# A change to a kernel

A Trainium2 kernel in raw Bass. Each change is traced through the code before it is run; then its result is given, and at the end why.

## The inputs

From the reference program:

~~~python
kernel_name = 'mk_seq_postln_d1_jaxref_r8_4d5402'
~~~

The reference program's inputs, by name, type and shape:

~~~text
L0_attn_x: float32 [16, 512, 128]
L0_attn_Win: float32 [772, 128]
L0_attn_conv_w: float32 [512, 4]
L0_attn_conv_b: float32 [512]
L0_attn_dt_bias: float32 [4]
L0_attn_A_log: float32 [4]
L0_attn_D: float32 [4]
L0_attn_norm_w: float32 [256]
L0_attn_Wout: float32 [128, 256]
L0_ffn_centroids: float32 [8, 128]
L0_ffn_W1: float32 [8, 128, 512]
L0_ffn_b1: float32 [8, 512]
L0_ffn_W2: float32 [8, 512, 128]
L0_ffn_b2: float32 [8, 128]
~~~

## The kernel

This version passes the check below. Parts that the changes do not touch are left out, as marked.

~~~python
from contextlib import ExitStack
import concourse.bass as bass
from concourse import mybir
from concourse.alu_op_type import AluOpType as ALU
F32 = mybir.dt.float32
BF16 = mybir.dt.bfloat16
I32 = mybir.dt.int32
U32 = mybir.dt.uint32
ACT = mybir.ActivationFunctionType
AX_X = mybir.AxisListType.X
P = 128
SEQS, TOKS = 16, 512
NC = TOKS // P
H, HD = 4, 64
DI = H * HD
CC = DI // P
# ... lines 17 to 22 left out
OUTW = E + P
GROUP = 4
PADN = 96
# ... lines 26 to 42 left out
G0 = GROUP
Q = 32
# ... lines 45 to 58 left out
        self.use = half + off // 2
    def plus(self, d):
        return Seq(self.half, self.off + d)
def wait(eng, sem, value):
    if not isinstance(value, int) or value > 0:
        eng.wait_ge(sem, value)
def build(nc, t, out):
    ctx = ExitStack()
    with ctx:
# ... lines 68 to 71 left out
        def sem(name):
            return ctx.enter_context(nc.semaphore(name))
# ... lines 74 to 91 left out
        ident = sb("ident", [P, P])
        upto = sb("upto", [P, P])
        after = sb("after", [P, P])
# ... lines 95 to 119 left out
        S = [sb(f"S{i}", [KS, P], BF16) for i in range(2)]
# ... lines 121 to 127 left out
        Gm = sb("Gm", [P, NC, P])
# ... lines 129 to 148 left out
        turned = sb("turned", [P, TOKS])
# ... lines 150 to 185 left out
        land = ([Gm[:, :, :], turned[:, :].rearrange("p (c d) -> p c d", c=NC)]
# ... lines 187 to 192 left out
              + [b2e_mem[:, 2 * k:2 * k + 2, :].rearrange("p k s -> p (k s)") for k in range(2)] + [tail[:, :]])
        yy = [big[:, 2 * i:2 * i + 2, :].rearrange("p k (c d) -> p k c d", c=NC)
              for big in (acc, xc[0]) for i in range(2)]
        fin = [b.rearrange("p (c d) -> p c d", c=NC) for b in (xc[1][:, k, :] for k in range(4))]
        fout = [big[:, k, :].rearrange("p (c d) -> p c d", c=NC) for big in sz for k in range(2)]
        yy_late = [xT[:, 2 * i:2 * i + 2, :].rearrange("p k (c d) -> p k c d", c=NC) for i in range(SEQS - EARLY)]
        fst = [sb(f"fst{n}", [P, NC, 6]) for n in range(SEQS)]
        fmv = [sb(f"fmv{n}", [P, NC, 2]) for n in range(SEQS)]
        fve = [sb(f"fve{n}", [P, NC]) for n in range(SEQS)]
        frs = [sb(f"frs{n}", [P, NC]) for n in range(SEQS)]
        fnb = [sb(f"fnb{n}", [P, NC]) for n in range(SEQS)]
        def expert_rows(n):
            return yy[n % FIN] if n < EARLY else yy_late[n - EARLY]
        def summed(n):
            return fin[n % FIN] if n < EARLY else yy_late[n - EARLY][:, 0]
        def result(n):
            return fout[n % FIN] if n < EARLY else yy_late[n - EARLY][:, 1]
        pj = [bank(f"pj{i}") for i in range(2)]
        pl = [bank(f"pl{i}") for i in range(2)]
        p4 = bank("p4")
        p5 = bank("p5")
        p6 = bank("p6")
        p7 = bank("p7")
        h_bank = (pl[0], pl[1], p5)
        def y_bank(j):
            return (p6, p7)[j % 2]
        w_in = sem("w_in")
        w_early = sem("w_early")
# ... lines 221 to 226 stand in the diff
        const_ready = sem("const_ready")
        const_step = sem("const_step")
        pool_const = sem("pool_const")
        seq_in = [sem(f"seq_in{i}") for i in range(SEQS)]
        xres_in = [sem(f"xres_in{i}") for i in range(2)]
        names_pe = ("xT_psum", "dt_psum", "proj_psum", "z_psum", "sums_psum", "diff_psum", "G_psum",
                    "tr_psum", "B0_psum", "off_psum", "y_psum", "state_psum", "ss_psum", "out_psum",
                    "rank_psum", "S_psum")
        (xT_psum, dt_psum, proj_psum, z_psum, sums_psum, diff_psum, G_psum, tr_psum, B0_psum, off_psum, y_psum,
         state_psum, ss_psum, out_psum, rank_psum, S_psum) = [sem(n) for n in names_pe]
        names_act = ("xT_ready", "abs_done", "ev_ready", "L_ready", "tap0_done", "Btok_ready", "sq_done", "cur_ready", "S_ready",
                     "rowB_ready", "eg_ready", "decays_ready", "xc_ready", "sz_ready",
                     "xD_ready")
        (xT_ready, abs_done, ev_ready, L_ready, tap0_done, Btok_ready, sq_done, cur_ready, S_ready, rowB_ready,
         eg_ready, decays_ready, xc_ready, sz_ready, xD_ready) = [sem(n) for n in names_act]
        names_dve = ("x1_ready", "Gm_ready", "M_ready", "Xdt_ready", "v_ready", "yv_ready", "state_ready",
                     "sp_step", "a_ready", "tap_done", "conv_done", "carried_ready", "ln_step", "ve_ready", "shift_ready",
                     "u_ready", "gate_step", "chosen_ready", "ms_ready", "pos_step", "rank_read",
                     "rows_ready", "parts_ready", "split_step")
        (x1_ready, Gm_ready, M_ready, Xdt_ready, v_ready, yv_ready, state_ready, sp_step, a_ready,
         tap_done, conv_done, carried_ready, ln_step, ve_ready, shift_ready, u_ready, gate_step, chosen_ready,
         ms_ready, pos_step, rank_read, rows_ready, parts_ready, split_step) = [sem(n) for n in names_dve]
        names_pool = ("slot_ready", "place_step", "picks_made", "Xdd_ready", "decayed_ready", "g_ready", "rms_ready", "rstd_ready", "scaled_ready")
        (slot_ready, place_step, picks_made, Xdd_ready, decayed_ready, g_ready, rms_ready, rstd_ready, scaled_ready) = [sem(n) for n in names_pool]
        scattered = [[sem(f"scattered_{'AB'[k]}{i}") for k in range(2)] for i in range(2)]
        table_step = sem("table_step")
        found_ready = sem("found_ready")
        table_out = sem("table_out")
        table_in = sem("table_in")
        spare_in = sem("spare_in")
        pads_known = sem("pads_known")
        pads_in = sem("pads_in")
        xs_in = [sem(f"xs_in{i}") for i in range(RING)]
        rows_out = [sem(f"rows_out{i}") for i in range(RING)]
        names_b = ("sT_psum", "w1e_ready", "h_psum", "hT_ready", "ye_psum", "ye_ready")
        biased = sem("biased")
        fetched = sem("fetched")
        (sT_psum, w1e_ready, h_psum, hT_ready, ye_psum, ye_ready) = [sem(n) for n in names_b]
        fin_out = [sem(f"fin_out{i}") for i in range(FIN)]
        last_half = sem("last_half")
        (moe_sum, fin_step, fve_ready, frs_ready, fnb_ready, fout_ready) = [
            sem(n) for n in ("moe_sum", "fin_step", "fve_ready", "frs_ready", "fnb_ready", "fout_ready")]
        W_EARLY = 6
        W_LOADS = 5
        MOE_W_LOADS = 3
        CONSTS = 5
        def wait_apart(eng, sem, value):
            if not isinstance(value, int):
                value = eng.to_reg(value)
            eng.wait_ge(const_ready, CONSTS)
            eng.wait_ge(sem, value)
        block = ctx.enter_context(nc.Block())
        x_seq = t["x"].rearrange("b (c p) d -> b p c d", p=P)
        out_seq = out.rearrange("b (p c) d -> b p c d", p=P)
        moe_seq = moe_rows.rearrange("(k b p c) d -> b p k c d", k=2, b=SEQS, p=P)
        def tokens(ap, n=H):
            return ap.rearrange("p (c h) -> p c h", h=n)
        def per_head(ap, c):
# ... lines 285 to 290 stand in the diff
            return (p5, c * OUTW) if c + 1 < NC else (p4, 0)
        def x0_bank(n):
            return (p5, 0) if n == 1 else (p4, 2 * P)
        def heads(ap):
            return ap.rearrange("p (h d) -> p h d", h=H)
        def is_last(s, k):
            return isinstance(s.n, int) and s.n > SEQS - 1 - k
        def slots(eng, slot_fn):
            for k in range(-1, SEQS):
                slot_fn(Seq(0, k), 0 <= k < SEQS, k < SEQS - 1, k > 0)
        def table_known(eng, j):
            eng.wait_ge(table_in, 16 if j < FULL else 32)
        def expert_of(eng, j):
            table_known(eng, j)
            return eng.value_load(table[0:1, 2 * j + 1:2 * j + 2], min_val=0, max_val=E - 1)
        def write_pads(eng, experts):
            eng.wait_ge(pads_known, 1)
            for k in experts:
                at = eng.value_load(pad_at[0:1, k:k + 1], min_val=k * REGION, max_val=k * REGION + TOKENS)
                eng.dma_start(sorted_rows[bass.ds(at, P), :], pad_tile[:, :]).then_inc(pads_in, 16)
        @block.sync
        def _(dq):
            for k in range(2):
                dq.dma_start(land[k], x_seq[k]).then_inc(seq_in[k], 16)
            for dst, name in ((w_xbc[:, :], "w_xbc"), (dt_bias[:, :], "dt_bias"), (conv_w[:, :, :], "conv_w")):
                dq.dma_start(dst, t[name]).then_inc(w_early, 16)
            for k in range(2, SEQS):
                dq.dma_start(land[k], x_seq[k]).then_inc(seq_in[k], 16)
            for dst, name in ((w_z[:, :], "w_z"), (skip[:, :], "skip"), (w_out[:, :, E:OUTW], "w_out")):
# ... lines 320 to 398 left out
        def _(pe):
            def project_block(q, k):
                if k == 0:
                    wait(pe, sz_ready, CC * (q.n - 1) + 1)
                else:
                    wait(pe, conv_done, XC * q.n + k - 1)
                pe.matmul(pj[k % 2][:, :], w_xbc[:, k * P:(k + 1) * P], xT[:, q.n, :],
                          start=True, stop=True).then_inc(proj_psum, 1)
            def z_block(q, k):
# ... lines 408 to 411 left out
                pe.matmul((pj[0], p6)[k][:, :], w_z[:, k * P:(k + 1) * P], xT[:, q.n, :],
# ... lines 413 to 415 left out
            def exponents(q, c):
                n = NC * q.n + c
                if c == 0:
                    pe.wait_ge(S_ready, q.n + 1)
                wait(pe, M_ready, n - 1)
                pe.matmul(pl[c % 2][:, :], ident_b[:, :], too_early[:, :].unsqueeze(1).broadcast_to([P, H, P]),
                          start=True, stop=False, skip_group_check=True)
                pe.matmul(pl[c % 2][:, :], S[q.par][:, :], pick_s[:, c, :], start=False, stop=False,
                          skip_group_check=True)
                for h in range(H):
                    mm = pe.matmul(pl[c % 2][:, h * P:(h + 1) * P], pick_t[:, c * H + h, :], S[q.par][:, :],
                                   start=False, stop=True, skip_group_check=True)
                mm.then_inc(diff_psum, 1)
            def enter_x(q):
                pe.wait_ge(seq_in[q], 16)
                wait(pe, xT_ready, q - 2)
                for c in range(NC):
                    mm = pe.transpose(x_bank(q)[:, c * P:(c + 1) * P], land[q][:, c, :], ident[:, :])
                mm.then_inc(xT_psum, 1)
            def steps_of(b):
                pe.wait_ge(xT_ready, GROUP * (b + 1))
                if b == 0:
                    pe.wait_ge(const_step, 3)
                wait(pe, steps_kept, b)
                for g in range(GROUP):
                    mm = pe.matmul(pl[1][Q * g:Q * (g + 1), :], w_dt[:, :], xT[:, GROUP * b + g, :],
                                   start=True, stop=True, skip_group_check=True)
                mm.then_inc(dt_psum, 1)
            def turn_steps(b):
# ... lines 445 to 452 stand in the diff
            def turn_w_out():
                pe.wait_ge(const_step, 4)
                for k in range(CC):
                    mm = pe.transpose(p4[:, (k + 1) * P:(k + 2) * P], w_out[:, k, E:OUTW], ident[:, :])
                mm.then_inc(fold_psum, 1)
            def fold_w_out():
                pe.wait_ge(folded, 1)
                for k in range(CC):
                    mm = pe.matmul(p4[:, 3 * P + k * E:3 * P + (k + 1) * E], turned[:, k * P:(k + 1) * P],
                                   w_dt[:, H:DT], start=True, stop=True)
                mm.then_inc(fold_psum, 1)
            def turn_first_x(q):
                o, at = x0_bank(q.n)
                pe.wait_ge(xc_ready, XC * q.n + CC)
                for k in range(CC):
                    mm = pe.transpose(o[:, at + k * P:at + (k + 1) * P], xc[q.par][:, k, 0:P], ident[:, :])
                mm.then_inc(tr_psum, 1)
            def sums(lo, hi, masks, done):
                for k, mask in enumerate(masks):
                    w = (hi - lo) * NC * H
                    at = k * w if done < 3 else OUTW
                    mm = pe.matmul(p4[:, at:at + w], mask[:, :], vals[:, lo:hi, 1, :],
                                   start=True, stop=True, skip_group_check=True)
                mm.then_inc(sums_psum, 1)
            def enter_all():
                q = Seq(0, 0)
                pe.wait_ge(pool_const, 2)
                enter_x(0)
                enter_x(1)
                pe.wait_ge(w_early, 16 * W_EARLY)
# ... lines 483 to 521 stand in the diff
                turn_first_x(q)
            def inner_products(q):
                pe.wait_ge(xc_ready, XC * (q.n + 1))
                wait(pe, ms_ready, q.n)
                for c in range(NC):
                    tok = slice(c * P, (c + 1) * P)
                    mm = pe.matmul(p7[:, tok], xc[q.par][:, CC, tok], xc[q.par][:, CC + 1, tok],
                                   start=True, stop=True)
                mm.then_inc(G_psum, 1)
            def ranks(r):
                picked = chosen[:, :, :].rearrange("p c e -> p (c e)")
                pe.wait_ge(chosen_ready, r.n + 1)
                pe.matmul(p4[:, E:(NC + 1) * E], ones_b[:, :], picked, start=True, stop=True)
                pe.matmul(p4[:, 0:NC * E], before_b[:, :], picked, start=False, stop=True,
                          skip_group_check=True)
                for k in range(1, NC):
                    mm = pe.matmul(p4[:, (k + 1) * E:(NC + 1) * E], ones_b[:, :], picked[:, 0:(NC - k) * E],
                                   start=False, stop=True, skip_group_check=True)
                mm.then_inc(rank_psum, 1)
            def transpose_rows(j):
                pe.wait_ge(xs_in[j % RING], 16 * (j // RING + 1))
                wait(pe, fetched, j - 1)
                pe.transpose(pj[j % 2][:, 0:P], xs[j % RING][:, 0:P], ident[:, :]).then_inc(sT_psum, 1)
            def up(j):
                if j == 2:
                    pe.wait_ge(x1_ready, NC * SEQS)
                pe.wait_ge(w1e_ready, j + 1)
                wait(pe, hT_ready, FB * (j - 2))
                for f in range(FB):
                    mm = pe.matmul(h_bank[j % 3][:, f * P:(f + 1) * P], w1e[j % 4][:, f * P:(f + 1) * P],
                                   sT[j % 4], start=True, stop=True)
                mm.then_inc(h_psum, 1)
            def down(j):
# ... lines 555 to 557 left out
                for f in range(FB):
                    mm = pe.matmul(y_bank(j)[:, 0:P], hT[j % 4][:, f, :], w2[:, bass.ds(e, 1), f, :].rearrange("p e d -> p (e d)"),
                                   start=(f == 0), stop=(f == FB - 1))
                mm.then_inc(ye_psum, 1)
            def slot_pe(s, scan, project, route):
# ... lines 563 to 566 left out
                for c in range(NC):
                    tok = slice(c * P, (c + 1) * P)
                    n = NC * s.n + c
                    if scan and c != 1 and (c + 1 < NC or project):
                        if not route and c == 0:
                            pe.wait_ge(steps_kept, SEQS // GROUP)
                        exponents(s if c + 1 < NC else q, (c + 1) % NC)
                    if scan:
# ... lines 575 to 578 left out
                        if c == 0:
                            pe.transpose(p5[:, CC * P:(CC + 1) * P], xc[s.par][:, CC, tok],
                                         ident[:, :]).then_inc(B0_psum, 1)
                            if s.n == 1:
                                turn_first_x(s)
                        else:
                            for k in range(CC):
                                mm = pe.transpose(p5[:, k * P:(k + 1) * P], xc[s.par][:, k, tok], ident[:, :])
                            if c + 1 < NC:
                                mm = pe.transpose(p5[:, CC * P:(CC + 1) * P], xc[s.par][:, CC, tok], ident[:, :])
                            mm.then_inc(tr_psum, 1)
                        if c > 0:
                            pe.wait_ge(state_ready, (NC - 1) * s.n + c)
                            pe.matmul(p6[:, 0:DI], xc[s.par][:, CC + 1, tok], state[(c - 1) % 2][:, :],
                                      start=True, stop=True).then_inc(off_psum, 1)
                    if project:
                        project_block(q, c)
# ... lines 596 to 607 left out
                    if scan:
# ... lines 609 to 612 left out
                        for h in range(H):
                            half = slice((h % 2) * HD, (h % 2 + 1) * HD)
                            mm = pe.matmul(p7[half, (h // 2) * P:(h // 2 + 1) * P],
                                           Xdt[c % 2][:, h * HD:(h + 1) * HD], M[c % 2][:, h, :],
                                           start=(h < 2), stop=(c == 0), skip_group_check=True)
                        if c > 0:
                            pe.wait_ge(carried_ready, (NC - 1) * s.n + c)
                            for k in range(CC):
                                mm = pe.matmul(p7[:, k * P:(k + 1) * P], carried[:, k * P:(k + 1) * P],
                                               ident[:, :], start=False, stop=True, skip_group_check=True)
                        mm.then_inc(y_psum, 1)
                        if c == 0 and s.n >= 2:
                            ranks(s.plus(-2))
                        if c + 1 < NC:
# ... lines 627 to 631 left out
                            pe.matmul(p6[:, DI:2 * DI], Btok[c % 2][:, :], Xdd[c % 2][:, :],
                                      start=True, stop=True).then_inc(state_psum, 1)
                if not route:
# ... lines 635 to 637 left out
                    sums(G0, SEQS, (upto, after), 2)
                if project:
                    z_block(q, 0)
                if scan:
                    pe.wait_ge(sq_done, NC * (s.n + 1))
                    pe.wait_ge(yv_ready, NC * (s.n + 1))
                    for c in range(NC):
                        for k in range(CC):
                            mm = pe.matmul(p7[:, c * PADN:(c + 1) * PADN], ysq[:, k, c * P:(c + 1) * P],
                                           ones[:, 0:PADN], start=(k == 0), stop=(k == CC - 1))
                    mm.then_inc(ss_psum, 1)
                if scan:
# ... lines 650 to 653 left out
                    for c in range(NC):
                        if c + 1 == NC:
                            if not route:
                                pe.wait_ge(decays_ready, 2)
                                pe.wait_ge(parts_ready, 2)
                                sums(G0, SEQS, (ones,), 3)
# ... lines 660 to 665 left out
                        for k in range(CC):
                            mm = pe.matmul(o[:, at:at + OUTW], gt[:, k, c * P:(c + 1) * P],
                                           w_out[:, k, :], start=(k == 0), stop=(k == CC - 1), skip_group_check=True)
                    mm.then_inc(out_psum, 1)
# ... lines 670 to 695 left out
        @block.scalar
        def _(act):
            act.dma_start(neg_a[:, :], t["A_log"]).then_inc(a_log_in, 16)
            for dst, name in ((w_dt[:, 0:H], "w_dt"), (w_gate[:, :], "w_gate"), (conv_b[:, :], "conv_b")):
                act.dma_start(dst, t[name]).then_inc(w_early, 16)
            for dst, name in ((norm_w[:, :], "norm_w"), (b1[:, :], "b1")):
                act.dma_start(dst, t[name]).then_inc(w_in, 16)
            act.wait_ge(a_log_in, 16)
            act.activation(neg_a[:, :], neg_a[:, :], ACT.Exp).then_inc(const_step, 1)
            def exp_exponents(n, c):
                act.wait_ge(diff_psum, n + 1)
                act.activation(pl[c % 2][:, :], pl[c % 2][:, :], ACT.Exp).then_inc(L_ready, 1)
            def enter_x(q):
                act.wait_ge(xT_psum, q + 1)
                act.copy(xT[:, q, :], x_bank(q)[:, :]).then_inc(xT_ready, 1)
            def enter_dt(g, lo, hi):
                e = ev[:, lo * NH:hi * NH]
                act.wait_ge(v_ready, hi // GROUP)
                act.activation(e, v[:, lo * NH:hi * NH], ACT.Abs).then_inc(abs_done, 1)
                act.wait_ge(abs_done, g + 1)
                act.activation(e, e, ACT.Exp, scale=-1.0).then_inc(ev_ready, 1)
            def decay(done, lo, hi, first, last):
                act.wait_ge(sums_psum, done)
                if done == 3:
                    act.wait_ge(x1_ready, NC)
                at = OUTW if done == 3 else 0
                act.activation(vals[:, lo:hi, first:last, :],
                               p4[:, at:at + (last - first) * (hi - lo) * NC * H].rearrange(
# ... lines 724 to 731 stand in the diff
                act.copy(turned[:, 0:CC * P], p4[:, P:(CC + 1) * P]).then_inc(folded, 1)
            def keep_folded():
                act.wait_ge(fold_psum, 3)
                act.copy(w_out[:, :, 0:E], p4[:, 3 * P:3 * P + CC * E].rearrange("p (k e) -> p k e", e=E)).then_inc(folded, 1)
            def set_current(q):
                wait(act, Xdt_ready, NC * (q.n - 1))
                wait(act, Xdd_ready, (NC - 1) * (q.n - 1))
                wait(act, decayed_ready, (NC - 2) * (q.n - 1))
                wait(act, carried_ready, (NC - 1) * (q.n - 1))
                if isinstance(q.n, int) and q.n <= G0:
                    act.wait_ge(a_ready, 1 if q.n < G0 else 2)
                    act.wait_ge(decays_ready, 1 if q.n < G0 else 3)
                    act.wait_ge(gates_in, 1 if q.n < G0 else SEQS // GROUP)
                wait(act, x1_ready, NC * (q.n - 1))
                act.copy(xres[q.par][:, :, 0:E], x_logits[:, q.n, :, :])
                act.copy(cur[q.par][:, :, :], vals[:, q.n, :, :]).then_inc(cur_ready, 1)
            def keep_parts(q, o):
                act.wait_ge(S_psum, q.n + 1)
                wait(act, diff_psum, NC * (q.n - 1))
                act.copy(S[q.par][:, :], o).then_inc(S_ready, 1)
            def tap0(q, c):
                act.wait_ge(proj_psum, XC * q.n + c + 1)
                wait(act, xc_ready, XC * (q.n - 1) + c + 1)
                act.activation(acc[:, c, :], pj[c % 2][:, :], ACT.Identity, bias=conv_b[:, c:c + 1],
                               scale=conv_w[:, c, TAPS - 1:TAPS]).then_inc(tap0_done, 1)
            def activate(q, k):
                act.wait_ge(conv_done, XC * q.n + k + 1)
                wait(act, y_psum, NC * (q.n - 1))
                act.activation(xc[q.par][:, k, :], acc[:, k, :], ACT.Silu).then_inc(xc_ready, 1)
            def skip_part(q, k):
                act.wait_ge(xc_ready, XC * q.n + k + 1)
                wait(act, yv_ready, NC * (q.n - 1))
                act.activation(xD[q.par][:, k, :], xc[q.par][:, k, :], ACT.Identity,
                               scale=skip[:, k:k + 1]).then_inc(xD_ready, 1)
            def keep_products(q):
                act.wait_ge(G_psum, q.n + 1)
                wait(act, M_ready, NC * q.n)
                act.copy(Gm[:, :, :], p7[:, :].rearrange("p (c k) -> p c k", c=NC)).then_inc(Gm_ready, 1)
            def gate_part(q, k):
                act.wait_ge(z_psum, CC * q.n + k + 1)
                wait(act, g_ready, NC * (q.n - 1))
                act.activation(sz[q.par][:, k, :], (pj[0], p6)[k][:, :], ACT.Silu).then_inc(sz_ready, 1)
            def enter_all():
                q = Seq(0, 0)
                enter_x(0)
# ... lines 777 to 806 stand in the diff
                for k in range(CC):
                    skip_part(q, k)
                gate_part(q, 0)
                keep_products(q)
                gate_part(q, 1)
            def square(s, c):
                act.wait_ge(yv_ready, NC * s.n + c + 1)
                wait(act, ss_psum, s.n)
                act.activation(ysq[:, :, c * P:(c + 1) * P], yv[c % 2][:, :, :],
                               ACT.Square).then_inc(sq_done, 1)
            def normalise(r, k):
                if k == 0:
                    act.wait_ge(shift_ready, r.n + 1)
                    act.wait_ge(rstd_ready, r.n + 1)
                    act.wait_ge(x1_ready, NC * (r.n + 1))
                act.activation(rowA[r.par][:, k, E:OUTW], rowA[r.par][:, k, E:OUTW], ACT.Identity,
                               bias=shift[:, k:k + 1], scale=rstd[:, k:k + 1]).then_inc(u_ready, 1)
            def second_rows(r):
                if not (isinstance(r.n, int) and r.n < 2):
                    act.wait_ge(scattered[r.par][1], 16 * NC * r.use)
                act.wait_ge(u_ready, NC * (r.n + 1))
                act.copy(rowB[r.par][:, :, E:OUTW], rowA[r.par][:, :, E:OUTW]).then_inc(rowB_ready, 1)
            def exp_logits(r):
                act.wait_ge(scaled_ready, r.n + 1)
                wait(act, chosen_ready, r.n)
                act.activation(eg[:, :, :], scaled[:, :, :], ACT.Exp, scale=-1.0).then_inc(eg_ready, 1)
            def slot_act(s, scan, project, route):
                q, r = s.plus(1), s.plus(-1)
                if project and not scan:
                    enter_all()
                    return
                for c in range(NC):
# ... lines 839 to 841 left out
                    if scan and c == 1:
                        act.wait_ge(state_psum, (NC - 1) * s.n + 1)
                        wait(act, state_ready, (NC - 1) * s.n)
                        act.copy(state[0][:, :], p6[:, DI:2 * DI]).then_inc(state_ready, 1)
                    if scan and c + 1 < NC:
# ... lines 847 to 850 left out
                        act.copy(Btok[c % 2][:, :], p5[:, CC * P:(CC + 1) * P]).then_inc(Btok_ready, 1)
                    if s.n == 1 and c == 0:
                        decay(3, G0, SEQS, 4, 5)
# ... lines 854 to 860 left out
                    if project and c == 3:
                        set_current(q)
# ... lines 863 to 873 left out
                if not route:
                    decay(2, G0, SEQS, 2, 4)
# ... lines 876 to 926 left out
        def _(dve):
# ... lines 928 to 938 left out
            dve.memset(w_dt[:, DT:Q], 0.0)
            dve.memset(parts[:, :, :], 0.0).then_inc(const_ready, 1)
            dve.memset(ones[:, :], 1.0).then_inc(const_ready, 1)
            dve.memset(ones_b[:, :], 1.0).then_inc(const_ready, 1)
            dve.memset(neg_half[:, :], -0.5).then_inc(const_ready, 1)
            dve.wait_ge(const_step, 1)
            link(dve.tensor_scalar(neg_a[:, :], neg_a[:, :], -1.0, None, ALU.mult))
            dve.wait_ge(w_early, 16 * W_EARLY)
            dve.wait_ge(fold_psum, 1)
            link(dve.scalar_tensor_tensor(out=w_dt[:, H:DT], in0=p6[:, 2 * P:2 * P + E], scalar=-1.0 / P,
                                          in1=w_gate[:, :], op0=ALU.mult, op1=ALU.add))
            def weigh_out():
                dve.wait_ge(w_in, 16 * W_LOADS)
                for k in range(CC):
                    ins = dve.tensor_scalar(w_out[:, k, E:OUTW], w_out[:, k, E:OUTW], norm_w[:, k:k + 1], None, ALU.mult)
                link(ins)
            def tap(q, k, j):
                done = (TAPS - 2) * (XC * q.n + k)
                if j == 1:
                    dve.wait_ge(tap0_done, XC * q.n + k + 1)
                else:
                    dve.wait_ge(tap_done, done + j - 1)
                ins = dve.scalar_tensor_tensor(
                    out=acc[:, k, j:TOKS], in0=pj[k % 2][:, 0:TOKS - j],
                    scalar=conv_w[:, k, TAPS - 1 - j:TAPS - j], in1=acc[:, k, j:TOKS],
                    op0=ALU.mult, op1=ALU.add)
                if j < TAPS - 1:
                    ins.then_inc(tap_done, 1)
                else:
# ... lines 968 to 974 stand in the diff
                                  ALU.add).then_inc(v_ready, 1)
                dve.tensor_copy(x_logits[:, GROUP * b:GROUP * (b + 1), :, :],
                                by_seq(p6[:, :])[:, :, :, H:DT]).then_inc(gates_in, 1)
            def softplus_step(g, lo, hi, k):
                seqs, w = hi - lo, (hi - lo) * NC * H
                t1, ratio, wsq, pp, mx = (b[:, 0:w] for b in sp)
                e = ev[:, lo * NH:hi * NH]
                if k == 0:
                    dve.wait_ge(ev_ready, g + 1)
                else:
                    dve.wait_ge(sp_step, SP_STEPS * g + k)
                if k == 0:
                    ins = dve.tensor_scalar(t1, e, 2.0, None, ALU.add)
                elif k == 1:
                    ins = dve.reciprocal(t1, t1)
                elif k == 2:
                    ins = dve.tensor_tensor(ratio, t1, e, ALU.mult)
                elif k == 3:
                    ins = dve.tensor_tensor(wsq, ratio, ratio, ALU.mult)
                elif k == 4:
                    ins = dve.tensor_scalar(pp, wsq, 1.0 / LOG_TERMS[0], None, ALU.mult)
                elif k < 10:
                    ins = dve.scalar_tensor_tensor(out=pp, in0=pp, scalar=1.0 / LOG_TERMS[k - 4], in1=wsq,
                                                   op0=ALU.add, op1=ALU.mult)
                elif k == 10:
                    ins = dve.scalar_tensor_tensor(out=pp, in0=pp, scalar=1.0, in1=ratio, op0=ALU.add,
                                                   op1=ALU.mult)
                elif k == 11:
                    ins = dve.tensor_scalar(mx, v[:, lo * NH:hi * NH], 0.0, None, ALU.max)
# ... lines 1004 to 1013 left out
            def split(g, lo, hi):
                sums = p4[:, 0:(hi - lo) * NH].rearrange("p (n e) -> p n e", e=NH)
                high, mid, low = (parts[:, lo:hi, Q * k:Q * k + NH] for k in range(3))
                link = chain(split_step, 3 * g)
                dve.wait_ge(sums_psum, g + 1)
                dve.wait_ge(decays_ready, g + 1)
                link(dve.tensor_copy(high, sums))
                link(dve.tensor_tensor(rest[:, lo:hi, :], sums, high, ALU.subtract))
                link(dve.tensor_copy(mid, rest[:, lo:hi, :]))
                dve.tensor_tensor(low, rest[:, lo:hi, :], mid, ALU.subtract).then_inc(parts_ready, 1)
            def mask_chunk(s, c):
# ... lines 1025 to 1028 left out
                dve.tensor_tensor(M[c % 2][:, :, :], pl[c % 2][:, :].rearrange("p (h t) -> p h t", h=H),
                                  Gm[:, c, :].unsqueeze(1).broadcast_to([P, H, P]),
# ... lines 1031 to 1148 left out
                                                  scalar=float(P), in1=seg_row[:, :], op0=ALU.mult, op1=ALU.add))
            expert = {}
            def know(j):
                expert[j] = expert_of(dve, j)
            def fetch(j):
                wait(dve, h_psum, j - 3)
                dve.wait_ge(sT_psum, j + 1)
                dve.tensor_copy(sT[j % 4], pj[j % 2][:, 0:P]).then_inc(fetched, 1)
                dve.tensor_copy(w1e[j % 4], w1[:, bass.ds(expert[j], 1), :].rearrange("p e f -> p (e f)")
                                ).then_inc(w1e_ready, 1)
            def weigh(j):
                k = j % RING
                dve.wait_ge(ye_psum, j + 1)
                if j >= 8:
                    dve.wait_ge(rows_out[(j - 8) % RING], 16 * ((j - 8) // RING + 1))
                dve.tensor_tensor(ye[j % 8], y_bank(j)[:, 0:P],
                                  b2[:, bass.ds(expert[j], 1), :].rearrange("p e d -> p (e d)"),
                                  ALU.add).then_inc(biased, 1)
                dve.wait_ge(biased, j + 1)
                dve.scalar_tensor_tensor(out=ye[j % 8], in0=ye[j % 8], scalar=xs[k][:, P + 1:P + 2],
                                         in1=xs[k][:, 0:P], op0=ALU.mult, op1=ALU.add).then_inc(ye_ready, 1)
            def slot_dve(s, scan, project, route):
                q, r = s.plus(1), s.plus(-1)
                if project and not scan:
                    for j in range(1, TAPS):
                        tap(q, 0, j)
                    tap(q, 1, 1)
                    tap(q, 1, 2)
                    enter_dt(0)
# ... lines 1178 to 1191 stand in the diff
                    return
                if scan:
                    dve.wait_ge(cur_ready, s.n + 1)
                    mask_chunk(s, 0)
                for c in range(NC):
                    n = NC * s.n + c
                    if project and c > 0:
                        tap(q, c - 1, 1)
                    if scan:
                        dve.wait_ge(tr_psum, n + 1)
                        wait(dve, Xdd_ready, (NC - 1) * s.n + max(c - 1, 0))
                        o, at = x0_bank(s.n) if c == 0 else (p5, 0)
                        dve.tensor_tensor(heads(Xdt[c % 2][:, :]), heads(o[:, at:at + DI]),
                                          per_head(cur[s.par][:, 0, :], c), ALU.mult).then_inc(Xdt_ready, 1)
                    if route and c == 0:
                        statistics(r)
                    if scan and c > 0:
                        dve.wait_ge(off_psum, (NC - 1) * s.n + c)
                        dve.tensor_tensor(heads(carried[:, :]), heads(p6[:, 0:DI]),
                                          per_head(cur[s.par][:, 2, :], c),
                                          ALU.mult).then_inc(carried_ready, 1)
                    if scan and c + 1 < NC:
                        mask_chunk(s, c + 1)
                    if project and c > 0:
                        tap(q, c - 1, 2)
                    if project and c > 0:
                        tap(q, c - 1, 3)
                    if scan:
                        dve.wait_ge(y_psum, n + 1)
# ... lines 1221 to 1225 left out
                    if scan and 0 < c < NC - 1:
                        dve.wait_ge(state_psum, (NC - 1) * s.n + c + 1)
                        if c > 0:
                            dve.wait_ge(decayed_ready, (NC - 2) * s.n + c)
                            dve.tensor_tensor(state[c % 2][:, :], p6[:, DI:2 * DI], decayed[:, :],
                                              ALU.add).then_inc(state_ready, 1)
                    if not route and c == 0:
                        for k in range(SP_AHEAD, SP_STEPS + 1):
                            softplus_step(1, G0, SEQS, k)
# ... lines 1235 to 1240 left out
                for j in range(1, TAPS):
                    if project:
                        tap(q, NC - 1, j)
                    if route and j < 3:
                        gate_values(r, j - 1)
                if not route:
                    split(1, G0, SEQS)
# ... lines 1248 to 1354 left out
        def _(pool):
# ... lines 1356 to 1360 left out
            step(pool.memset(ident[:, :], 0.0))
            step(pool.affine_select(out=ident[:, :], in_=ident[:, :], compare_op=ALU.not_equal, fill=1.0,
                                    base=0, pattern=[[-1, P]], channel_multiplier=1))
            step(pool.tensor_copy(ident_b[:, :], ident[:, :]))
# ... lines 1365 to 1399 left out
            def make_picks():
                step(pool.tensor_tensor(which[:, :], ident[0:KS, 0:NH], ident[0:KS, Q:Q + NH], ALU.add))
                step(pool.tensor_tensor(which[:, :], which[:, :], ident[0:KS, 2 * Q:2 * Q + NH], ALU.add))
# ... lines 1403 to 1583 left out
~~~

## The check

Each version is built for the chip and then run in the instruction-level simulator with its race detector on. The run must end, and the outputs must be finite and agree with the reference within bounds. A version can fail by a data race, a semaphore race, a deadlock, NaN or inf, wrong values, a read of memory that it has not written, or a refusal by the build. The simulator fills memory that was never written with NaN and refuses most reads of bytes that still belong to an earlier tile.

## Change 1, to the kernel above

~~~diff
--- before.py
+++ after.py
@@ -221,6 +221,7 @@
         moe_w_in = sem("moe_w_in")
         a_log_in = sem("a_log_in")
         gates_in = sem("gates_in")
+        steps_turned = sem("steps_turned")
         steps_kept = sem("steps_kept")
         fold_psum = sem("fold_psum")
         folded = sem("folded")
@@ -285,6 +286,8 @@
             return ap[:, c * H:(c + 1) * H].unsqueeze(2).broadcast_to([P, H, HD])
         def by_seq(ap):
             return ap.rearrange("p (c n e) -> p n c e", c=NC, e=Q)
+        def step_rows(b):
+            return (turned[:, :], Gm[:, :, :].rearrange("p c k -> p (c k)"))[b % 2]
         def x_bank(q):
             return (p5, p7, pl[0])[q % 3]
         def out_place(c):
@@ -445,8 +448,8 @@
                 pe.wait_ge(steps_kept, b + 1)
                 wait(pe, gates_in, b)
                 for c in range(NC):
-                    mm = pe.transpose(p6[:, c * P:(c + 1) * P], turned[:, c * P:(c + 1) * P], ident[:, :])
-                mm.then_inc(dt_psum, 1)
+                    mm = pe.transpose(p6[:, c * P:(c + 1) * P], step_rows(b)[:, c * P:(c + 1) * P], ident[:, :])
+                mm.then_inc(steps_turned, 1)
             def sum_gates():
                 pe.wait_ge(const_step, 2)
                 pe.matmul(p6[:, 2 * P:2 * P + E], ones[:, :], w_gate[:, :], start=True, stop=True).then_inc(fold_psum, 1)
@@ -483,39 +486,36 @@
                 sum_gates()
                 pe.wait_ge(xT_ready, 1)
                 project_block(q, 0)
-                enter_x(2)
-                enter_x(3)
+                for k in range(2, 5):
+                    enter_x(k)
                 project_block(q, 1)
-                enter_x(4)
                 steps_of(0)
                 enter_x(5)
+                enter_x(6)
                 turn_steps(0)
-                enter_x(6)
+                for k in range(7, 11):
+                    enter_x(k)
+                steps_of(1)
+                for k in range(11, 14):
+                    enter_x(k)
                 project_block(q, 2)
-                enter_x(7)
-                enter_x(8)
-                steps_of(1)
-                project_block(q, 3)
-                enter_x(9)
-                turn_steps(1)
-                for k in range(10, 13):
-                    enter_x(k)
-                steps_of(2)
-                enter_x(13)
-                turn_steps(2)
                 enter_x(14)
                 enter_x(15)
                 pe.wait_ge(const_ready, CONSTS)
                 pe.wait_ge(a_ready, 1)
                 sums(0, G0, (upto, after, ones), 1)
+                steps_of(2)
+                project_block(q, 3)
+                turn_steps(1)
                 steps_of(3)
+                turn_steps(2)
+                turn_steps(3)
                 pe.wait_ge(parts_ready, 1)
                 turn_parts(q, p4[0:KS, 2 * P:3 * P])
                 pe.wait_ge(picks_made, 1)
                 exponents(q, 0)
                 pe.wait_ge(w_in, 16 * W_LOADS)
                 z_block(q, 0)
-                turn_steps(3)
                 pe.wait_ge(gates_in, SEQS // GROUP)
                 z_block(q, 1)
                 inner_products(q)
@@ -724,8 +724,9 @@
                                    "p (k n e) -> p n k e", k=last - first, e=NC * H),
                                ACT.Exp).then_inc(decays_ready, 1)
             def keep_steps(b):
-                act.wait_ge(dt_psum, 2 * b + 1)
-                act.copy(turned[:, :], pl[1][:, :]).then_inc(steps_kept, 1)
+                act.wait_ge(dt_psum, b + 1)
+                wait(act, steps_turned, b - 1)
+                act.copy(step_rows(b), pl[1][:, :]).then_inc(steps_kept, 1)
             def keep_turned():
                 act.wait_ge(fold_psum, 2)
                 act.wait_ge(S_psum, 2)
@@ -777,30 +778,29 @@
                 enter_x(1)
                 act.wait_ge(w_early, 16 * W_EARLY)
                 tap0(q, 0)
-                enter_x(2)
-                enter_x(3)
+                for k in range(2, 5):
+                    enter_x(k)
                 tap0(q, 1)
-                enter_x(4)
                 keep_steps(0)
-                enter_x(5)
+                for k in range(5, 8):
+                    enter_x(k)
+                enter_dt(0, 0, G0)
+                for k in range(8, 11):
+                    enter_x(k)
+                keep_steps(1)
+                for k in range(11, 14):
+                    enter_x(k)
                 tap0(q, 2)
-                enter_x(6)
-                enter_dt(0, 0, G0)
-                enter_x(7)
-                enter_x(8)
+                enter_x(14)
+                enter_x(15)
+                decay(1, 0, G0, 2, 5)
+                set_current(q)
+                keep_steps(2)
                 tap0(q, 3)
-                keep_steps(1)
-                for k in range(9, 13):
-                    enter_x(k)
-                keep_steps(2)
-                for k in range(13, SEQS):
-                    enter_x(k)
-                decay(1, 0, G0, 2, 5)
                 keep_steps(3)
                 keep_parts(q, p4[0:KS, 2 * P:3 * P])
+                enter_dt(1, G0, SEQS)
                 exp_exponents(0, 0)
-                set_current(q)
-                enter_dt(1, G0, SEQS)
                 act.wait_ge(w_in, 16 * W_LOADS)
                 for k in range(XC):
                     activate(q, k)
@@ -968,7 +968,7 @@
                     ins.then_inc(conv_done, 1)
             def enter_dt(b):
                 at = b * GROUP * NH
-                dve.wait_ge(dt_psum, 2 * b + 2)
+                dve.wait_ge(steps_turned, b + 1)
                 dve.tensor_tensor(v[:, at:at + GROUP * NH].rearrange("p (n c h) -> p n c h", n=GROUP, h=H),
                                   by_seq(p6[:, :])[:, :, :, 0:H],
                                   dt_bias[:, :].unsqueeze(1).unsqueeze(1).broadcast_to([P, GROUP, NC, H]),
@@ -1178,14 +1178,16 @@
                     tap(q, 1, 3)
                     for k in range(SP_STEPS + 1):
                         softplus_step(0, 0, G0, k)
-                        if k in (1, 4, 7, 10):
-                            tap(q, 2 + k // 10, k // 3 % 3 + 1)
+                    tap(q, 2, 1)
+                    tap(q, 2, 2)
+                    split(0, 0, G0)
+                    tap(q, 2, 3)
                     enter_dt(1)
+                    tap(q, 3, 1)
+                    enter_dt(2)
                     tap(q, 3, 2)
-                    enter_dt(2)
-                    split(0, 0, G0)
+                    enter_dt(3)
                     tap(q, 3, 3)
-                    enter_dt(3)
                     weigh_out()
                     for k in range(SP_AHEAD):
                         softplus_step(1, G0, SEQS, k)
~~~

### Trace

1. Hunks in order.
- New semaphore `steps_turned`.
- New `step_rows(b)`: `turned` for even b, flattened `Gm` for odd b; both [128, 512].
- PE `turn_steps` reads `step_rows(b)`, writes p6, increments `steps_turned` instead of `dt_psum`.
- PE `enter_all` reordered (banks p5, p7, pl[0], pl[1], pj, p4, p6); `turn_steps(3)` moves ahead of `turn_parts` and `z_block(q, 0)`.
- ACT `keep_steps` waits `dt_psum >= b+1` and `steps_turned >= b-1`, writes `step_rows(b)`.
- ACT `enter_all` reordered; `set_current(q)` moves up behind `decay(1, ...)`, `enter_dt(1)` ahead of `exp_exponents(0, 0)`.
- DVE `enter_dt` waits `steps_turned >= b+1`.
- DVE prologue reordered; `split(0)` moves ahead of `enter_dt(1)`.

2. Counts. `dt_psum` is now raised only by `steps_of`, so value b+1 means `steps_of(b)` done. `steps_turned` reaches b+1 after `turn_steps(b)`. Each has one incrementing engine, and the Trainium skill, "PSUM — Partial Sum Buffer", states that matmuls start and complete in program order. `wait(pe, steps_kept, b)` still holds `steps_of(b)` off pl[1] until copy b-1 is done.

3. Reuse of `step_rows`. `keep_steps(2)` overwrites `turned`, last read by `turn_steps(0)`: waits `steps_turned >= 1`. `keep_steps(3)` overwrites `Gm`, read by `turn_steps(1)`: waits `steps_turned >= 2`. Each read follows `pe.wait_ge(steps_kept, b + 1)`, so the bytes are written first.

4. `Gm` is also `land[0]` and `turned` is `land[1]`. Can `keep_steps(1)` overwrite `Gm` before PE `enter_x(0)` has read it? The copy waits `dt_psum >= 2`, raised by `steps_of(1)`, which comes after `enter_x(0)`; ACT has also passed `xT_psum >= 1`, which is attached to that transpose. `keep_products(0)` later writes `Gm`, last read by `turn_steps(3)`; it waits `G_psum >= 1` from `inner_products`, and ACT earlier passes `v_ready >= 4`, which descends from `steps_turned >= 4`. Both ordered.

5. Liveness, first part, with `TAPS` read as 4 from the calls `tap(q, c-1, 1..3)`. PE: x0, x1, `sum_gates`, project 0, x2 to x4 (`xT_ready >= q-2`), project 1 (`conv_done >= 0`, skipped). ACT: x0, x1, `tap0(0)`, x2 to x4, `tap0(1)`, `keep_steps(0)`. `steps_of(0)` needs `xT_ready >= 4` and `const_step >= 3`; met. PE x5, x6 need `xT_ready` 3, 4. `turn_steps(0)` needs `steps_kept >= 1`. PE x7 needs 5 (x0 to x4 copied). ACT x5 to x7, then `enter_dt(0)` needs `v_ready >= 1`: DVE has done taps of block 0, `tap(1,1)`, `tap(1,2)`, then `enter_dt(0)` on `steps_turned >= 1`. PE x8, x9, x10 need 6, 7, 8, all copied before ACT's `enter_dt`. No cycle.

6. Second part. `steps_of(1)` needs `xT_ready >= 8`, `steps_kept >= 1`. PE x11 to x13 need 9 to 11; ACT copies x8 to x10, then `keep_steps(1)` (`dt_psum >= 2`, `steps_turned` wait 0). Project 2 needs `conv_done >= 1`, from `tap(0,3)`. PE x14, x15 need 12, 13: ACT x11, x12. `a_ready >= 1` comes from the softplus steps (incrementing line left out; the PE wait is unchanged); these need only `ev_ready >= 1` and precede `tap(q, 2, 1)` on DVE. `sums(...,1)` runs; ACT `tap0(2)`, x14, x15, `decay(1)`.

7. `set_current` for q.n = 0: the negative waits are skipped; `a_ready >= 1`, `decays_ready >= 1`, `gates_in >= 1` are all available. It reads `x_logits[:, 0]` (written in DVE `enter_dt(0)`, covered by `gates_in`) and `vals[:, 0]`. The same-engine read of `decay`'s output is covered by `act.wait_ge(decays_ready, 1)`. Its writes to `xres[0]` and `cur[0]` come earlier now; whether those alias an input landing buffer lies in lines left out, though ACT has by then copied x15, so all PE reads of `land` are complete.

8. Third part. `steps_of(2)`: `xT_ready >= 12`, `steps_kept >= 2`. Project 3: `conv_done >= 2`, from `tap(1,3)`. `turn_steps(1)`: `steps_kept >= 2`, `gates_in >= 1`. ACT `keep_steps(2)`: `dt_psum >= 3`, `steps_turned >= 1`; `tap0(3)`: `proj_psum >= 4`. `steps_of(3)`: `xT_ready >= 16`, `steps_kept >= 3`. DVE: `tap(2,1)`, `tap(2,2)`, `split(0)` (`sums_psum`, `decays_ready` at 1), `tap(2,3)`, `enter_dt(1)` gives `gates_in` 2. `turn_steps(2)`: `steps_kept >= 3`, `gates_in >= 2`. `keep_steps(3)`: `dt_psum >= 4`, `steps_turned >= 2`. DVE `tap(3,1)`, `enter_dt(2)` on `steps_turned >= 3`. `turn_steps(3)`: `steps_kept >= 4`, `gates_in >= 3`. DVE `enter_dt(3)` gives `v_ready` 4 without needing ACT beyond `keep_steps(3)`. ACT `keep_parts`, `enter_dt(1)` (`v_ready >= 16 // 4`), `exp_exponents`. The tap order 2,1 / 2,2 / 2,3 / 3,1 / 3,2 / 3,3 keeps the `tap_done` counts at 5, 6, 7, 8. Every wait is reachable.

9. Bank p6, first use. `turn_steps(0)` overwrites p6 where `sum_gates` wrote and DVE read it for `w_dt`. `steps_of(0)` waits `const_step >= 3` first and reads `w_dt`; the increments are neg_a on ACT and two `link` calls, the second being that p6 read (`link` itself is left out). `turn_steps(b)` waits `gates_in >= b`, on the DVE copy after the `v` read; this pair is untouched by the diff and both reads are on one FIFO queue. `z_block(q, 1)` writes p6 after `pe.wait_ge(gates_in, SEQS // GROUP)`.

10. pl[0]. It is `x_bank` for q = 2, 5, 8, 11, 14, and `exponents(q, 0)` writes it. The last ACT read is x14; `steps_of(3)` has waited `xT_ready >= 16` before that. p7 (x13) and p5 (x15) are covered by the same wait.

11. pj[0]. Does `z_block(q, 0)` overwrite pj[0] while DVE `tap(2,3)` still reads it? `z_block`'s own waits are left out. On the printed lines PE passes `gates_in >= 2` in `turn_steps(2)`, and DVE issues `enter_dt(1)` after `tap(2,3)`; `turn_steps(3)` adds `gates_in >= 3`, whose producer comes after `tap(3,1)`. The cover rests on DVE queue order, strict FIFO by the same PSUM page, with a semaphore on a later instruction. Project 2 against ACT `tap0(0)` and taps of block 0: `conv_done >= 1` closes it.

12. p4. `sums(...,1)` is its first write; `decay(1)` and `split(0)` read it in turn, `split` waiting `decays_ready >= 1`, so ACT and DVE do not overlap in the bank. `turn_parts` writes p4 after `parts_ready >= 1`, raised by the last `split` step, chained after both reads of `sums`.

13. ACT `enter_dt(1)` writes `ev[:, 4*NH:16*NH]`, disjoint from group 0's slice, and reads `v` behind `v_ready >= 4`. `exp_exponents(0, 0)` waits `diff_psum >= 1`, which needs `S_ready >= 1` from `keep_parts`, issued earlier on ACT.

14. Weighing. The three streams interleave without a cycle, the semaphore counts match, and no new memory is allocated; `Gm` was already a transpose source as `land[0]`. The riskiest new access is the write of `Gm` in `keep_steps(3)` against `turn_steps(1)`, closed by `wait(act, steps_turned, b - 1)`. Next is `z_block(q, 0)` on pj[0], covered through `gates_in` and lines left out. The forecast is a pass.

Verdict before the run: it passes the check (chance of passing: 80 in 100).

### Result

The version passed the check. It also gave the right result on a Trainium2 chip.

## Why change 1 passed

A near version failed with a data race:

~~~text
PsumBankConflict: PSUM bank conflict (core 0): DVE READ(p6) and the earlier PE WRITE(p6) both use PSUM bank 6, partitions 0-31, and nothing orders them: the earlier instruction is PE instruction #92 and engine DVE is only synchronized with PE instructions through #87.
Prior Instruction I-2625 :  PE Matmult out=[dt.float32@p6_set+384:[[512, 128], [1, 128]]] in=[dt.float32@ident_set:[[128, 128], [1, 128]], dt.float32@turned_set+384:[[512, 128], [1, 128]]] start_tensor_calc=True stop_tensor_calc=True is_transpose=True tile_size=(128, 128) tile_position=(0, 0)  update:S[dt_psum]++1
[cut]
~~~

From that version to this one:

~~~diff
--- before.py
+++ after.py
@@ -222,4 +222,5 @@
         a_log_in = sem("a_log_in")
         gates_in = sem("gates_in")
+        steps_turned = sem("steps_turned")
         steps_kept = sem("steps_kept")
         fold_psum = sem("fold_psum")
@@ -286,4 +287,6 @@
         def by_seq(ap):
             return ap.rearrange("p (c n e) -> p n c e", c=NC, e=Q)
+        def step_rows(b):
+            return (turned[:, :], Gm[:, :, :].rearrange("p c k -> p (c k)"))[b % 2]
         def x_bank(q):
             return (p5, p7, pl[0])[q % 3]
@@ -446,6 +449,6 @@
                 wait(pe, gates_in, b)
                 for c in range(NC):
-                    mm = pe.transpose(p6[:, c * P:(c + 1) * P], turned[:, c * P:(c + 1) * P], ident[:, :])
-                mm.then_inc(dt_psum, 1)
+                    mm = pe.transpose(p6[:, c * P:(c + 1) * P], step_rows(b)[:, c * P:(c + 1) * P], ident[:, :])
+                mm.then_inc(steps_turned, 1)
             def sum_gates():
                 pe.wait_ge(const_step, 2)
@@ -722,6 +725,7 @@
                                ACT.Exp).then_inc(decays_ready, 1)
             def keep_steps(b):
-                act.wait_ge(dt_psum, 2 * b + 1)
-                act.copy(turned[:, :], pl[1][:, :]).then_inc(steps_kept, 1)
+                act.wait_ge(dt_psum, b + 1)
+                wait(act, steps_turned, b - 1)
+                act.copy(step_rows(b), pl[1][:, :]).then_inc(steps_kept, 1)
             def keep_turned():
                 act.wait_ge(fold_psum, 2)
@@ -965,5 +969,5 @@
             def enter_dt(b):
                 at = b * GROUP * NH
-                dve.wait_ge(dt_psum, 2 * b + 2)
+                dve.wait_ge(steps_turned, b + 1)
                 dve.tensor_tensor(v[:, at:at + GROUP * NH].rearrange("p (n c h) -> p n c h", n=GROUP, h=H),
                                   by_seq(p6[:, :])[:, :, :, 0:H],
~~~

The weakest place is DVE `enter_dt(b)` reading p6 after `turn_steps(b)`. In the original kernel `steps_of` and `turn_steps` alternated strictly on PE, so `dt_psum >= 2 * b + 2` meant that turn b was done.

The new PE order breaks that alternation: steps 0, turn 0, steps 1, steps 2, turn 1, steps 3, turn 2, turn 3. With the shared counter these give 1 to 8, so `enter_dt(1)`, waiting for 4, is released by `steps_of(2)`, while `turn_steps(1)` raises 5.

The near version's message fits. I-2625 is the last transpose of a turn (p6+384, `turned`+384, `dt_psum++`), PE instruction #92, and DVE is synchronized only through #87. Counting the matmuls and transposes of the printed PE `enter_all` from 1, #87 is the last matmul of `steps_of(2)`, #88 is `project_block(q, 3)`, and #89 to #92 are the four transposes of `turn_steps(1)`.

The rule comes from the code: a wait value names one producer only while the order of increments is fixed. Here `mm.then_inc(steps_turned, 1)` and `dve.wait_ge(steps_turned, b + 1)` tie the read to its own turn. `dt_psum` now counts `steps_of` alone, which makes `act.wait_ge(dt_psum, b + 1)` exact.

The Trainium skill, "PSUM — Partial Sum Buffer", states that two engines in one bank and quadrant at once raise a collision error and read wrong data. The near version on a chip: not run.

The trace in hindsight. Step 2 decided it: one producer function per counter, so `steps_turned >= b + 1` means `turn_steps(b)` is done. Step 8 carried that through the new order.

Step 14 named the `Gm` write in `keep_steps(3)` as riskiest, whereas the near version's run points at the DVE read of p6, for which step 9 tested only the overwrites.

Step 6 (`a_ready`), step 7 (aliases of `xres` and `cur`), step 9 (`link`) and step 11 (the waits of `z_block`) rested on left-out lines, and so did step 12's "its first write". Steps 9 and 11 also leaned on DVE queue order. The race detector flagged none of these, and the chip run gave the right result.

To carry over. When calls are reordered on an engine where two functions increment one semaphore, list the increments in the new order and check which one now meets each wait value. A formula such as `2 * b + 2` holds only while the two producers alternate.
